# A change to a kernel

A Trainium2 kernel in raw Bass. Each change is traced through the code before it is run; then its result is given, and at the end why.

## The inputs

The reference program's inputs, by name, type and shape:

~~~text
dense_ctx: float32 [2048, 16]
ids: int32 [2048, 27]
tbl_0: float32 [1250, 128]
tbl_1: float32 [1250, 128]
tbl_2: float32 [125000, 128]
tbl_3: float32 [1250, 128]
tbl_4: float32 [1000, 128]
tbl_5: float32 [1000, 128]
tbl_6: float32 [12500, 128]
tbl_7: float32 [1250, 128]
tbl_8: float32 [1000, 128]
tbl_9: float32 [12500, 128]
tbl_10: float32 [1000, 128]
tbl_11: float32 [1000, 128]
tbl_12: float32 [12500, 128]
tbl_13: float32 [1250, 128]
tbl_14: float32 [1250, 128]
tbl_15: float32 [1250, 128]
tbl_16: float32 [12500, 128]
tbl_17: float32 [1000, 128]
tbl_18: float32 [12500, 128]
tbl_19: float32 [12500, 128]
tbl_20: float32 [1000, 128]
tbl_21: float32 [12500, 128]
tbl_22: float32 [1250, 128]
tbl_23: float32 [1000, 128]
tbl_24: float32 [1000, 128]
tbl_25: float32 [1000, 128]
tbl_26: float32 [12500, 128]
W_top1: float32 [367, 512]
b_top1: float32 [512]
W_top2: float32 [512, 256]
b_top2: float32 [256]
W_top3: float32 [256, 1]
~~~

## The kernel

This version passes the check below.

~~~python
import concourse.bass as bass
from concourse import mybir
from contextlib import ExitStack
import numpy as np
P = 128
FEATURES = 27
DIM = 128
DENSE = 16
MACRO = 2 * P
N_ONE_HOT = 11
GROUP = 4
def feature_order(table_rows):
    one_hot = sorted(range(len(table_rows)), key=lambda f: (table_rows[f], f))[:N_ONE_HOT]
    return [f for f in range(len(table_rows)) if f not in one_hot], one_hot
def pair_blocks():
    return [(1, 0, 8, 0, 8, 8), (1, 0, 16, 0, 8, 16), (1, 0, 24, 0, 2, 24), (3, 8, 4, 0, 4, 4), (6, 4, 2, 0, 2, 2),
            (13, 2, 1, 0, 1, 1), (26, 1, 0, 0, 1, 1)]
def pair_rows(order):
    rows = []
    for count, step, r0, c0, height, width in pair_blocks():
        for b in range(count):
            for r in range(height):
                for c in range(width):
                    j, i = order[b * step + r0 + r + 1], order[b * step + c0 + c]
                    rows.append(max(i, j) * (max(i, j) - 1) // 2 + min(i, j))
    assert sorted(rows) == list(range(FEATURES * (FEATURES - 1) // 2))
    return rows
def build(nc, dense_t, index_t, ids_t, tables, w1, b1, w2, b2, w3, out):
    f32, f32r, i32 = mybir.dt.float32, mybir.dt.float32r, mybir.dt.int32
    ALU, ACT = mybir.AluOpType, mybir.ActivationFunctionType
    gathered, one_hot = feature_order([t.shape[0] for t in tables])
    NG, NO = len(gathered), len(one_hot)
    MACROS = ids_t.shape[0]
    LAST = MACROS - 1
    TILES = 2 * MACROS
    ROWS_P = 125
    CHUNKS = [tables[f].shape[0] // ROWS_P for f in one_hot]
    WIDTHS = sorted(set(CHUNKS))
    HID1, HID2 = w2.shape
    NJ = FEATURES - 1
    BLOCK = 32
    QUADS = P // 4
    BANK = 512
    QB = QUADS // 2
    PAIRS = FEATURES * NJ // 2
    KC = 3
    K_PAIRS = PAIRS - 2 * P
    K_LAST = K_PAIRS + DENSE + 1
    N1, N2 = HID1 // P, HID2 // P
    TG = NG // GROUP
    RING = 2 * TG
    SLOTS = 3
    OHR = 8
    BANKS = 4
    GROUPS = [(k, 2) for k in range(0, NO - 1, 2)] + [(NO - 1, 1)]
    STEPS = [(k, n, c) for k, n in GROUPS for c in range(CHUNKS[k])]
    OPM = len(STEPS)
    FIRST_STEP = [STEPS.index((k, n, 0)) for k, n in GROUPS] + [OPM]
    assert NG == TG * GROUP and all(CHUNKS[k] == CHUNKS[k + n - 1] for k, n in GROUPS)
    assert all(tables[f].shape[0] == ROWS_P * c for f, c in zip(one_hot, CHUNKS)) and N2 == 2
    STAGE = [k % 4 for k in range(NO - 1)] + [3]
    STAGE_USE = [STAGE[:k].count(STAGE[k]) for k in range(NO)]
    bank_uses = [("look", 0, g) for g in range(4)]
    for m in range(MACROS):
        bank_uses += [("turn", 2 * m, g) for g in range(TG)] + [("look", m, 4), ("look", m, 5)]
        bank_uses += [("look", m + 1, g) for g in (0, 1) if m < LAST]
        bank_uses += [("turn", 2 * m + 1, g) for g in range(TG)]
        bank_uses += [("look", m + 1, g) for g in (2, 3) if m < LAST]
    use_of = {u: i for i, u in enumerate(bank_uses)}
    ctx = ExitStack()
    with ctx:
        def sb(name, shape, dt=f32):
            return ctx.enter_context(nc.sbuf_tensor(name, shape, dt))
        def sem(name):
            return ctx.enter_context(nc.semaphore(name))
        ident = sb("ident", [P, P])
        row_ids = {w: sb(f"row_ids{w}", [P, w]) for w in WIDTHS}
        table_hi = [sb(f"table_hi{k}", [P, CHUNKS[k], DIM], f32r) for k in range(NO)]
        table_lo = [sb(f"table_lo{k}", [P, CHUNKS[k], DIM], f32r) for k in range(NO)]
        index = sb("index", [P, TILES * NG], i32)
        rows = [sb(f"rows{r}", [P, GROUP * DIM]) for r in range(RING)]
        id_rows = sb("id_rows", [P, NO, MACRO], i32)
        hot = [sb(f"hot{s}", [P, 2, MACRO], f32r) for s in range(OHR)]
        emb = [sb(f"emb{s}", [P, QUADS, 4, FEATURES]) for s in range(SLOTS)]
        byj = sb("byj", [P, 2, NJ, BLOCK])
        feats = sb("feats", [P, 2, PAIRS])
        feats_t = sb("feats_t", [P, KC, MACRO])
        w1_sb = sb("w1_sb", [P, KC, HID1])
        w2_sb = sb("w2_sb", [P, N1, HID2])
        b2_sb = sb("b2_sb", [P, N2])
        w3_sb = sb("w3_sb", [P, N2])
        h1 = sb("h1", [P, N1, MACRO])
        h2 = sb("h2", [P, N2, MACRO])
        ones = sb("ones", [P, 1])
        weighed_h2 = sb("weighed_h2", [P, MACRO])
        y_row = sb("y_row", [1, MACRO])
        late_emb = emb[2][:, :, :, :].rearrange("p q s f -> p (q s f)")
        late_byj = byj[:, :, :, :].rearrange("p h j i -> p (h j i)")
        def stage(k):
            w = CHUNKS[k]
            free = late_byj[:, 0:w * DIM] if STAGE[k] == 3 else late_emb[:, STAGE[k] * 1024:STAGE[k] * 1024 + w * DIM]
            return free.rearrange("p (c d) -> p c d", c=w)
        look = [ctx.enter_context(nc.psum_tensor(f"look{i}", [P, BANK], f32)) for i in range(BANKS)]
        prod = ctx.enter_context(nc.psum_tensor("prod", [P, 2, BANK], f32))
        mlp = [ctx.enter_context(nc.psum_tensor(f"mlp{i}", [P, BANK], f32)) for i in range(2)]
        tail_banks = [[mlp[1], mlp[0], mlp[0], mlp[1]], [look[0], look[1], look[2], look[3]]]
        zeroed = sem("zeroed")
        consts_made = sem("consts_made")
        pads_set = sem("pads_set")
        weights_in = sem("weights_in")
        stage_in = [sem(f"stage_in{s}") for s in range(4)]
        hi_made = sem("hi_made")
        lo_made = sem("lo_made")
        index_in = sem("index_in")
        rows_in = [sem(f"rows_in{r}") for r in range(RING)]
        ids_in = [sem(f"ids_in{g}") for g in range(len(GROUPS))]
        hot_made = sem("hot_made")
        hot_used = sem("hot_used")
        turned_rows = sem("turned_rows")
        look_read = sem("look_read")
        prod_full = sem("prod_full")
        blocks_turned = sem("blocks_turned")
        pairs_packed = sem("pairs_packed")
        dense_in = sem("dense_in")
        turned_full, turned_read = sem("turned_full"), sem("turned_read")
        l1_full, l1_read = sem("l1_full"), sem("l1_read")
        l2_full, l2_read = sem("l2_full"), sem("l2_read")
        h2_half_weighed = sem("h2_half_weighed")
        h2_weighed = sem("h2_weighed")
        l3_full, l3_read = sem("l3_full"), sem("l3_read")
        y_out = sem("y_out")
        N_WEIGHTS = KC + 4
        block = ctx.enter_context(nc.Block())
        @block.sync
        def _(sp):
            def load_table(k):
                if STAGE_USE[k] > 0:
                    before = max(x for x in range(k) if STAGE[x] == STAGE[k])
                    sp.wait_ge(lo_made, before + 1)
                rows_of = tables[one_hot[k]].rearrange("(p c) d -> p c d", c=CHUNKS[k])
                for lo, hi in ((0, 112), (112, ROWS_P)):
                    sp.dma_start(stage(k)[lo:hi, :, :], rows_of[lo:hi, :, :]).then_inc(stage_in[STAGE[k]], 16)
            def load_ids(m, g):
                k, n = GROUPS[g]
                if m > 0:
                    sp.wait_ge(hot_made, (m - 1) * OPM + FIRST_STEP[g + 1])
                sp.dma_start(id_rows[:, k:k + n, :],
                             ids_t[m:m + 1, k:k + n, :].broadcast_to([P, n, MACRO])).then_inc(ids_in[g], 16)
            def load_weights():
                for c in range(KC):
                    n = P if c < KC - 1 else K_LAST - 1
                    sp.dma_start(w1_sb[0:n, c, :], w1[c * P:c * P + n, :]).then_inc(weights_in, 16)
                sp.dma_start(w1_sb[K_LAST - 1:K_LAST, KC - 1, :], b1).then_inc(weights_in, 16)
                sp.dma_start(w2_sb[:, :, :], w2.rearrange("(c p) n -> p c n", p=P)).then_inc(weights_in, 16)
                sp.dma_start(b2_sb[:, :], b2).then_inc(weights_in, 16)
                sp.dma_start(w3_sb[:, :], w3).then_inc(weights_in, 16)
            def store_y(u):
                sp.wait_ge(l3_read, u + 1)
                sp.dma_start(out[u * MACRO:(u + 1) * MACRO, :].rearrange("b o -> o b"),
                             y_row[0:1, :]).then_inc(y_out, 16)
            def store_last_y(h):
                sp.wait_ge(l3_read, LAST + h + 1)
                at = LAST * MACRO + h * P
                sp.dma_start(out[at:at + P, :].rearrange("b o -> o b"),
                             y_row[0:1, h * P:(h + 1) * P]).then_inc(y_out, 16)
            load_table(0)
            load_ids(0, 0)
            load_table(1)
            load_table(2)
            load_table(3)
            load_ids(0, 1)
            load_ids(0, 2)
            for k in range(4, NO):
                load_table(k)
                if k in (4, 6, 8):
                    load_ids(0, k // 2 + 1)
            load_weights()
            for m in range(1, MACROS):
                for g in range(len(GROUPS)):
                    load_ids(m, g)
                if m >= 3:
                    store_y(m - 3)
            store_y(LAST - 2)
            store_y(LAST - 1)
            store_last_y(0)
            store_last_y(1)
            sp.wait_ge(y_out, 16 * (MACROS + 1))
        @block.gpsimd
        def _(pool):
            nc.gpsimd.memset(ident[:, :], 0.0).then_inc(zeroed, 1)
            for w in WIDTHS:
                nc.gpsimd.iota(row_ids[w][:, :], pattern=[[1, w]], base=0, channel_multiplier=w,
                               allow_small_or_imprecise_dtypes=True).then_inc(consts_made, 1)
            pool.wait_ge(zeroed, 1)
            nc.gpsimd.affine_select(out=ident[:, :], in_=ident[:, :], compare_op=ALU.not_equal, fill=1.0,
                                    base=0, pattern=[[-1, P]], channel_multiplier=1).then_inc(consts_made, 1)
            pool.wait_ge(index_in, 16)
            for t in range(TILES):
                for g in range(TG):
                    r = (t * TG + g) % RING
                    if t >= 2:
                        pool.wait_ge(turned_rows, (t - 2) * TG + g + 1)
                    for i in range(GROUP):
                        f = gathered[g * GROUP + i]
                        at = t * NG + g * GROUP + i
                        nc.gpsimd.indirect_dma_start(
                            out=rows[r][:, i * DIM:(i + 1) * DIM], out_offset=None, in_=tables[f],
                            in_offset=bass.IndirectOffsetOnAxis(ap=index[:, at:at + 1], axis=0),
                        ).then_inc(rows_in[r], 16)
        @block.tensor
        def _(pe):
            pe.wait_ge(consts_made, len(WIDTHS) + 1)
            pe.wait_ge(pads_set, 3)
            def open_bank(use):
                i = use_of[use]
                if i >= BANKS:
                    pe.wait_ge(look_read, i - BANKS + 1)
                return look[i % BANKS]
            def turn_rows(t, first=0, last=TG):
                for g in range(first, last):
                    r = (t * TG + g) % RING
                    bank = open_bank(("turn", t, g))
                    pe.wait_ge(rows_in[r], 16 * GROUP * ((t * TG + g) // RING + 1))
                    for i in range(GROUP):
                        done = nc.tensor.transpose(bank[:, i * P:(i + 1) * P], rows[r][:, i * DIM:(i + 1) * DIM],
                                                   ident[:, :])
                    done.then_inc(turned_rows, 1)
            def look_up(m, g, t=None, quads=()):
                k, n = GROUPS[g]
                bank = open_bank(("look", m, g))
                if m == 0:
                    pe.wait_ge(lo_made, k + n)
                for c in range(CHUNKS[k]):
                    x = m * OPM + FIRST_STEP[g] + c
                    pe.wait_ge(hot_made, x + 1)
                    for i in range(n):
                        seen = hot[x % OHR][0:ROWS_P, i, :]
                        half = bank[:, i * MACRO:(i + 1) * MACRO]
                        nc.tensor.matmul(half, table_hi[k + i][0:ROWS_P, c, :], seen,
                                         start=(c == 0 and i == 0), stop=False, skip_group_check=True)
                        last = nc.tensor.matmul(half, table_lo[k + i][0:ROWS_P, c, :], seen,
                                                start=False, stop=(c == CHUNKS[k] - 1), skip_group_check=True)
                    last.then_inc(hot_used, 1)
                    if quads and quads[c + 1] > quads[c]:
                        products(t, quads[c], quads[c + 1])
            def products(t, lo, hi):
                if lo == 0:
                    pe.wait_ge(look_read, max(use_of["turn", t, TG - 1], use_of["look", t // 2, 5]) + 1)
                    if t > 0:
                        pe.wait_ge(blocks_turned, t)
                e = emb[t % SLOTS]
                for q in range(lo, hi):
                    bank = prod[:, q // QB, 0:NJ * QB].rearrange("p (j q) -> p j q", q=QB)
                    for s in range(4):
                        last = nc.tensor.matmul(bank[BLOCK * s:BLOCK * s + NJ, :, q % QB],
                                                e[:, q, s, 0:NJ], e[:, q, s, 1:FEATURES],
                                                start=True, stop=True, tile_position=(0, BLOCK * s))
                if hi == QUADS:
                    last.then_inc(prod_full, 1)
            def turn_chunk(c, h, bank, at):
                n = P if c < KC - 1 else K_PAIRS
                return nc.tensor.transpose(bank[0:n, at:at + P], feats[:, h, c * P:c * P + n], ident[:, :])
            def layer1_units(bank, at, n, lo, hi):
                for c in range(KC):
                    k = P if c < KC - 1 else K_LAST
                    done = nc.tensor.matmul(bank[:, at:at + hi - lo], w1_sb[0:k, c, n * P:(n + 1) * P],
                                            feats_t[0:k, c, lo:hi], start=(c == 0), stop=(c == KC - 1))
                return done
            def layer2_units(bank, at, n, lo, hi):
                for c in range(N1):
                    done = nc.tensor.matmul(bank[:, at:at + hi - lo], w2_sb[:, c, n * P:(n + 1) * P],
                                            h1[:, c, lo:hi], start=(c == 0), stop=(c == N1 - 1))
                return done
            def turn_feats(u):
                pe.wait_ge(pairs_packed, u + 1)
                if u > 0:
                    pe.wait_ge(l2_read, u)
                for c in (0, 1):
                    for h in range(2):
                        last = turn_chunk(c, h, mlp[0], c * MACRO + h * P)
                last.then_inc(turned_full, 1)
                if u > 0:
                    pe.wait_ge(l3_read, u)
                for h in range(2):
                    last = turn_chunk(2, h, mlp[1], h * P)
                last.then_inc(turned_full, 1)
            def layer1(u):
                pe.wait_ge(turned_read, u * 2 + 2)
                pe.wait_ge(dense_in, u * 16 + 16)
                if u == 0:
                    pe.wait_ge(weights_in, 16 * N_WEIGHTS)
                for n in range(N1):
                    last = layer1_units(mlp[n // 2], (n % 2) * MACRO, n, 0, MACRO)
                    if n % 2 == 1:
                        last.then_inc(l1_full, 1)
            def layer2(u):
                pe.wait_ge(l1_read, u * 2 + 2)
                for n in range(N2):
                    last = layer2_units(mlp[0], n * MACRO, n, 0, MACRO)
                last.then_inc(l2_full, 1)
            def layer3(u):
                pe.wait_ge(h2_weighed, u + 1)
                nc.tensor.matmul(mlp[1][0:1, 0:MACRO], ones[:, :], weighed_h2[:, :],
                                 start=True, stop=True).then_inc(l3_full, 1)
            def turn_tail(h):
                pe.wait_ge(pairs_packed, LAST + h + 1)
                for c in range(KC):
                    last = turn_chunk(c, h, tail_banks[h][0], c * P)
                last.then_inc(turned_full, 1)
            def layer1_tail(h):
                pe.wait_ge(turned_read, LAST * 2 + h + 1)
                if h == 0:
                    pe.wait_ge(dense_in, LAST * 16 + 16)
                    pe.wait_ge(l2_read, LAST)
                for n in range(N1):
                    last = layer1_units(tail_banks[h][1], n * P, n, h * P, (h + 1) * P)
                last.then_inc(l1_full, 1)
            def layer2_tail(h):
                pe.wait_ge(l1_read, LAST * 2 + h + 1)
                for n in range(N2):
                    last = layer2_units(tail_banks[h][2], n * P, n, h * P, (h + 1) * P)
                last.then_inc(l2_full, 1)
            def layer3_tail(h):
                pe.wait_ge(l2_read, LAST + h + 1)
                if h == 0:
                    pe.wait_ge(l3_read, LAST)
                for c in range(N2):
                    last = nc.tensor.matmul(tail_banks[h][3][0:1, 0:P], w3_sb[:, c:c + 1], h2[:, c, h * P:(h + 1) * P],
                                            start=(c == 0), stop=(c == N2 - 1))
                last.then_inc(l3_full, 1)
            FIRST_QUADS = (0, 0, 0, 0, 0, 4, 8, 12, 16)
            THEN_QUADS = (16, 18, 20, 22, 24, 26, 28, 30, 32)
            def macro(m):
                turn_rows(2 * m)
                look_up(m, 4)
                look_up(m, 5)
                if m > 1:
                    layer3(m - 2)
                if m < LAST:
                    look_up(m + 1, 0, 2 * m, FIRST_QUADS)
                if m > 0:
                    turn_feats(m - 1)
                if m < LAST:
                    look_up(m + 1, 1, 2 * m, THEN_QUADS)
                else:
                    products(2 * m, 0, QUADS)
                if m > 0:
                    layer1(m - 1)
                if m < LAST:
                    turn_rows(2 * m + 1)
                if m > 0:
                    layer2(m - 1)
                if m < LAST:
                    look_up(m + 1, 2, 2 * m + 1, FIRST_QUADS)
                    look_up(m + 1, 3, 2 * m + 1, THEN_QUADS)
            for g in range(4):
                look_up(0, g)
            for m in range(MACROS):
                macro(m)
            turn_rows(TILES - 1, 0, TG - 1)
            turn_tail(0)
            layer1_tail(0)
            layer3(LAST - 1)
            layer2_tail(0)
            turn_rows(TILES - 1, TG - 1, TG)
            layer3_tail(0)
            products(TILES - 1, 0, QUADS)
            turn_tail(1)
            layer1_tail(1)
            layer2_tail(1)
            layer3_tail(1)
        @block.scalar
        def _(act):
            def load_dense(u):
                if u > 0:
                    act.wait_ge(l1_full, u * 2)
                act.dma_start(feats_t[K_PAIRS:K_PAIRS + DENSE, KC - 1, :],
                              dense_t[:, u * MACRO:(u + 1) * MACRO]).then_inc(dense_in, 16)
            def round_table(k):
                act.wait_ge(stage_in[STAGE[k]], 32 * (STAGE_USE[k] + 1))
                nc.scalar.copy(table_hi[k][0:ROWS_P, :, :], stage(k)[0:ROWS_P, :, :]).then_inc(hi_made, 1)
            def copy_turned(t, first=0, last=TG):
                for g in range(first, last):
                    act.wait_ge(turned_rows, t * TG + g + 1)
                    nc.scalar.copy(emb[t % SLOTS][:, :, :, g * GROUP:(g + 1) * GROUP].rearrange("p q s f -> p f s q"),
                                   look[use_of["turn", t, g] % BANKS][:, :].rearrange("p (f s q) -> p f s q", s=4, q=QUADS)
                                   ).then_inc(look_read, 1)
            def copy_looked_up(m, g):
                k, n = GROUPS[g]
                act.wait_ge(hot_used, m * OPM + FIRST_STEP[g + 1])
                bank = look[use_of["look", m, g] % BANKS][:, 0:n * MACRO].rearrange("p (f b) -> p f b", f=n)
                for h in range(2):
                    done = nc.scalar.copy(
                        emb[(2 * m + h) % SLOTS][:, :, :, NG + k:NG + k + n].rearrange("p q s f -> p f s q"),
                        bank[:, :, h * P:(h + 1) * P].rearrange("p f (s q) -> p f s q", s=4))
                done.then_inc(look_read, 1)
            def relu1(u):
                for i in range(2):
                    act.wait_ge(l1_full, u * 2 + i + 1)
                    nc.scalar.activation(h1[:, 2 * i:2 * i + 2, :].rearrange("p n b -> p (n b)"),
                                         mlp[i][:, :], ACT.Relu).then_inc(l1_read, 1)
            def relu2(u):
                act.wait_ge(l2_full, u + 1)
                if u > 0:
                    act.wait_ge(h2_weighed, u)
                else:
                    act.wait_ge(weights_in, 16 * N_WEIGHTS)
                for n in range(N2):
                    done = nc.scalar.activation(h2[:, n, :], mlp[0][:, n * MACRO:(n + 1) * MACRO], ACT.Relu,
                                                bias=b2_sb[:, n:n + 1])
                done.then_inc(l2_read, 1)
            def relu1_tail(h):
                act.wait_ge(l1_full, LAST * 2 + h + 1)
                nc.scalar.activation(h1[:, :, h * P:(h + 1) * P],
                                     tail_banks[h][1][:, :].rearrange("p (n b) -> p n b", n=N1),
                                     ACT.Relu).then_inc(l1_read, 1)
            def relu2_tail(h):
                act.wait_ge(h2_weighed, LAST)
                act.wait_ge(l2_full, LAST + h + 1)
                for n in range(N2):
                    done = nc.scalar.activation(h2[:, n, h * P:(h + 1) * P], tail_banks[h][2][:, n * P:(n + 1) * P],
                                                ACT.Relu, bias=b2_sb[:, n:n + 1])
                done.then_inc(l2_read, 1)
            def macro(m):
                copy_turned(2 * m)
                copy_looked_up(m, 4)
                copy_looked_up(m, 5)
                if m < LAST:
                    act.wait_ge(prod_full, 2 * m + 1)
                    copy_looked_up(m + 1, 0)
                    copy_looked_up(m + 1, 1)
                if m > 0:
                    relu1(m - 1)
                    load_dense(m)
                if m < LAST:
                    copy_turned(2 * m + 1)
                if m > 0:
                    relu2(m - 1)
                if m < LAST:
                    copy_looked_up(m + 1, 2)
                    copy_looked_up(m + 1, 3)
            act.dma_start(index[:, :], index_t).then_inc(index_in, 16)
            act.wait_ge(pads_set, 3)
            load_dense(0)
            for k in range(4):
                round_table(k)
            for g in range(4):
                round_table(2 * g + 4)
                if 2 * g + 5 < NO:
                    round_table(2 * g + 5)
                copy_looked_up(0, g)
            for m in range(MACROS):
                macro(m)
            copy_turned(TILES - 1, 0, TG - 1)
            relu1_tail(0)
            relu2_tail(0)
            copy_turned(TILES - 1, TG - 1, TG)
            relu1_tail(1)
            relu2_tail(1)
        @block.vector
        def _(dve):
            nc.vector.memset(prod[:, :, :], 0.0).then_inc(pads_set, 1)
            nc.vector.memset(feats_t[96:P, KC - 1, :], 1.0).then_inc(pads_set, 1)
            nc.vector.memset(ones[:, :], 1.0).then_inc(pads_set, 1)
            dve.wait_ge(consts_made, len(WIDTHS) + 1)
            def make_rest(k):
                dve.wait_ge(hi_made, k + 1)
                nc.vector.tensor_tensor(table_lo[k][0:ROWS_P, :, :], stage(k)[0:ROWS_P, :, :],
                                        table_hi[k][0:ROWS_P, :, :].bitcast(f32), ALU.subtract).then_inc(lo_made, 1)
            def make_hot(m, g, first=0, last=None):
                k, n = GROUPS[g]
                if first == 0:
                    dve.wait_ge(ids_in[g], 16 * (m + 1))
                for c in range(first, CHUNKS[k] if last is None else last):
                    x = m * OPM + FIRST_STEP[g] + c
                    if x >= OHR:
                        dve.wait_ge(hot_used, x - OHR + 1)
                    nc.vector.tensor_scalar(hot[x % OHR][0:ROWS_P, 0:n, :], id_rows[0:ROWS_P, k:k + n, :],
                                            row_ids[CHUNKS[k]][0:ROWS_P, c:c + 1], None, ALU.is_equal
                                            ).then_inc(hot_made, 1)
            def copy_feats_t(u):
                dve.wait_ge(turned_full, u * 2 + 1)
                nc.vector.tensor_copy(feats_t[:, 0:2, :].rearrange("p c b -> p (c b)"), mlp[0][:, :]).then_inc(turned_read, 1)
                dve.wait_ge(turned_full, u * 2 + 2)
                nc.vector.tensor_copy(feats_t[0:K_PAIRS, 2, :], mlp[1][0:K_PAIRS, 0:MACRO]).then_inc(turned_read, 1)
            def copy_tail(h):
                dve.wait_ge(turned_full, LAST * 2 + h + 1)
                bank = tail_banks[h][0]
                nc.vector.tensor_copy(feats_t[:, 0:2, h * P:(h + 1) * P],
                                      bank[:, 0:2 * P].rearrange("p (c b) -> p c b", c=2))
                nc.vector.tensor_copy(feats_t[0:K_PAIRS, 2, h * P:(h + 1) * P],
                                      bank[0:K_PAIRS, 2 * P:3 * P]).then_inc(turned_read, 1)
            def turn_blocks(t):
                dve.wait_ge(prod_full, t + 1)
                if t >= 2:
                    dve.wait_ge(pairs_packed, t // 2)
                nc.vector.transpose(byj[:, t % 2, :, :],
                                    prod[:, :, 0:NJ * QB].rearrange("p b (j q) -> p j b q", q=QB)
                                    ).then_inc(blocks_turned, 1)
            def pack_pairs(m, lo, hi):
                dve.wait_ge(blocks_turned, 2 * m + hi)
                if m > 0:
                    dve.wait_ge(turned_full, 2 * m)
                cells = byj[:, lo:hi, :, :].rearrange("p h j i -> p h (j i)")
                to = 0
                for count, step, r0, c0, height, width in pair_blocks():
                    at, size = r0 * BLOCK + c0, count * height * width
                    if count == 1:
                        part = byj[:, lo:hi, r0:r0 + height, c0:c0 + width]
                        packed = feats[:, lo:hi, to:to + size].rearrange("p h (r c) -> p h r c", r=height)
                    elif height == 1:
                        part = cells[:, :, at:NJ * BLOCK:step * (BLOCK + 1)]
                        packed = feats[:, lo:hi, to:to + size]
                    else:
                        span = step * (BLOCK + 1)
                        part = cells[:, :, 0:count * span].rearrange("p h (b x) -> p h b x", x=span)
                        part = part[:, :, :, r0 * BLOCK:(r0 + height) * BLOCK]
                        part = part.rearrange("p h b (r i) -> p h b r i", i=BLOCK)[:, :, :, :, c0:c0 + width]
                        packed = feats[:, lo:hi, to:to + size].rearrange("p h (b r c) -> p h b r c", b=count, r=height)
                    done = nc.vector.tensor_copy(packed, part)
                    to += size
                done.then_inc(pairs_packed, 1)
            def weigh_h2(u):
                dve.wait_ge(l2_read, u + 1)
                if u > 0:
                    dve.wait_ge(l3_full, u)
                nc.vector.tensor_scalar(weighed_h2[:, :], h2[:, 0, :], w3_sb[:, 0:1], None, ALU.mult
                                        ).then_inc(h2_half_weighed, 1)
                dve.wait_ge(h2_half_weighed, u + 1)
                nc.vector.scalar_tensor_tensor(weighed_h2[:, :], h2[:, 1, :], w3_sb[:, 1:2], weighed_h2[:, :],
                                               ALU.mult, ALU.add).then_inc(h2_weighed, 1)
            def copy_y(u):
                dve.wait_ge(l3_full, u + 1)
                if u > 0:
                    dve.wait_ge(y_out, u * 16)
                nc.vector.tensor_copy(y_row[0:1, :], mlp[1][0:1, 0:MACRO]).then_inc(l3_read, 1)
            def copy_tail_y(h):
                dve.wait_ge(l3_full, LAST + h + 1)
                if h == 0:
                    dve.wait_ge(y_out, LAST * 16)
                nc.vector.tensor_copy(y_row[0:1, h * P:(h + 1) * P], tail_banks[h][3][0:1, 0:P]).then_inc(l3_read, 1)
            def macro(m):
                make_hot(m, 4, 6)
                make_hot(m, 5)
                if m > 0:
                    pack_pairs(m - 1, 0, 2)
                if m > 1:
                    copy_y(m - 2)
                if m == LAST:
                    return
                make_hot(m + 1, 0)
                make_hot(m + 1, 1, 0, 4)
                if m > 0:
                    copy_feats_t(m - 1)
                make_hot(m + 1, 1, 4)
                make_hot(m + 1, 2, 0, 6)
                turn_blocks(2 * m)
                make_hot(m + 1, 2, 6)
                make_hot(m + 1, 3, 0, 4)
                if m > 0:
                    weigh_h2(m - 1)
                make_hot(m + 1, 3, 4)
                make_hot(m + 1, 4, 0, 6)
                turn_blocks(2 * m + 1)
            for g in range(4):
                make_rest(2 * g)
                make_rest(2 * g + 1)
                make_hot(0, g)
            for k in range(8, NO):
                make_rest(k)
            make_hot(0, 4, 0, 6)
            for m in range(MACROS):
                macro(m)
            copy_feats_t(LAST - 1)
            turn_blocks(TILES - 2)
            pack_pairs(LAST, 0, 1)
            copy_tail(0)
            weigh_h2(LAST - 1)
            copy_y(LAST - 1)
            copy_tail_y(0)
            turn_blocks(TILES - 1)
            pack_pairs(LAST, 1, 2)
            copy_tail(1)
            copy_tail_y(1)
def kernel(**inputs):
    import concourse.bacc as bacc
    from concourse.bass_utils import run_bass_kernel_spmd
    nc = bacc.Bacc("TRN2", target_bir_lowering=False, num_devices=1)
    arrays = {}
    def give(name, array):
        array = np.ascontiguousarray(array)
        arrays[f"in_{name}"] = array
        return nc.dram_tensor(f"in_{name}", array.shape, mybir.dt.from_np(array.dtype), kind="ExternalInput").ap()
    tables = [np.asarray(inputs[f"tbl_{f}"]) for f in range(FEATURES)]
    gathered, one_hot = feature_order([t.shape[0] for t in tables])
    w1 = np.asarray(inputs["W_top1"])
    pairs = FEATURES * (FEATURES - 1) // 2
    rows = pair_rows(gathered + one_hot) + list(range(pairs, w1.shape[0]))
    ids = np.asarray(inputs["ids"])
    out = nc.dram_tensor("out_0", (ids.shape[0], 1), mybir.dt.float32, kind="ExternalOutput").ap()
    ids_t = ids[:, one_hot].reshape(-1, MACRO, len(one_hot)).transpose(0, 2, 1)
    index_t = ids[:, gathered].reshape(-1, P, len(gathered)).transpose(1, 0, 2).reshape(P, -1)
    build(nc, give("dense_t", np.asarray(inputs["dense_ctx"]).T), give("index_t", index_t), give("ids_t", ids_t),
          [give(f"tbl_{f}", t) for f, t in enumerate(tables)],
          give("w1", w1[rows]), give("b1", np.asarray(inputs["b_top1"]).reshape(1, -1)),
          give("w2", inputs["W_top2"]), give("b2", np.asarray(inputs["b_top2"]).reshape(-1, P).T),
          give("w3", np.asarray(inputs["W_top3"]).reshape(-1, P).T), out)
    return run_bass_kernel_spmd(nc, [arrays], core_ids=[0]).results[0]["out_0"]
~~~

## The check

Each version is built for the chip and then run in the instruction-level simulator with its race detector on. The run must end, and the outputs must be finite and agree with the reference within bounds. A version can fail by a data race, a semaphore race, a deadlock, NaN or inf, wrong values, a read of memory that it has not written, or a refusal by the build. The simulator fills memory that was never written with NaN and refuses most reads of bytes that still belong to an earlier tile. The race detector takes semaphore waits and drains, with what follows from them, as order. Queue order serves between TensorE's matmuls and transposes, except in the row-tile case below; on another engine it does not order a compute instruction's write after an earlier compute instruction's read, whatever the distance. It also counts as data races, when nothing orders them, two engines on one PSUM bank and 32-partition quadrant, reads included; two matmuls from different row tiles of one tiling mode into one bank and quadrant; and two Pool instructions in which different Q7 cores both read or both write the same 16 partitions, the cores being counted from each operand's start partition. A wait on an engine's compute instruction covers its earlier compute instructions. Most reads of SBUF or PSUM bytes last written under another tensor's name are refused, padding included.

## Change 1, to the kernel above

~~~diff
--- before.py
+++ after.py
@@ -51,6 +51,7 @@
     RING = 2 * TG
     SLOTS = 3
     OHR = 8
+    HOT_W = MACRO + 2
     BANKS = 4
     GROUPS = [(k, 2) for k in range(0, NO - 1, 2)] + [(NO - 1, 1)]
     STEPS = [(k, n, c) for k, n in GROUPS for c in range(CHUNKS[k])]
@@ -79,8 +80,8 @@
         table_lo = [sb(f"table_lo{k}", [P, CHUNKS[k], DIM], f32r) for k in range(NO)]
         index = sb("index", [P, TILES * NG], i32)
         rows = [sb(f"rows{r}", [P, GROUP * DIM]) for r in range(RING)]
-        id_rows = sb("id_rows", [P, NO, MACRO], i32)
-        hot = [sb(f"hot{s}", [P, 2, MACRO], f32r) for s in range(OHR)]
+        id_rows = [sb(f"id_rows{g}", [P, n * HOT_W], i32) for g, (k, n) in enumerate(GROUPS)]
+        hot = [sb(f"hot{s}", [P, 2 * HOT_W], f32r) for s in range(OHR)]
         emb = [sb(f"emb{s}", [P, QUADS, 4, FEATURES]) for s in range(SLOTS)]
         byj = sb("byj", [P, 2, NJ, BLOCK])
         feats = sb("feats", [P, 2, PAIRS])
@@ -144,7 +145,7 @@
                 k, n = GROUPS[g]
                 if m > 0:
                     sp.wait_ge(hot_made, (m - 1) * OPM + FIRST_STEP[g + 1])
-                sp.dma_start(id_rows[:, k:k + n, :],
+                sp.dma_start(id_rows[g][:, 0:n * MACRO].rearrange("p (f b) -> p f b", f=n),
                              ids_t[m:m + 1, k:k + n, :].broadcast_to([P, n, MACRO])).then_inc(ids_in[g], 16)
             def load_weights():
                 for c in range(KC):
@@ -234,7 +235,7 @@
                     x = m * OPM + FIRST_STEP[g] + c
                     pe.wait_ge(hot_made, x + 1)
                     for i in range(n):
-                        seen = hot[x % OHR][0:ROWS_P, i, :]
+                        seen = hot[x % OHR][0:ROWS_P, i * MACRO:(i + 1) * MACRO]
                         half = bank[:, i * MACRO:(i + 1) * MACRO]
                         nc.tensor.matmul(half, table_hi[k + i][0:ROWS_P, c, :], seen,
                                          start=(c == 0 and i == 0), stop=False, skip_group_check=True)
@@ -462,6 +463,8 @@
             nc.vector.memset(prod[:, :, :], 0.0).then_inc(pads_set, 1)
             nc.vector.memset(feats_t[96:P, KC - 1, :], 1.0).then_inc(pads_set, 1)
             nc.vector.memset(ones[:, :], 1.0).then_inc(pads_set, 1)
+            for g, (k, n) in enumerate(GROUPS):
+                nc.vector.memset(id_rows[g][:, n * MACRO:n * HOT_W], 0)
             dve.wait_ge(consts_made, len(WIDTHS) + 1)
             def make_rest(k):
                 dve.wait_ge(hi_made, k + 1)
@@ -475,7 +478,8 @@
                     x = m * OPM + FIRST_STEP[g] + c
                     if x >= OHR:
                         dve.wait_ge(hot_used, x - OHR + 1)
-                    nc.vector.tensor_scalar(hot[x % OHR][0:ROWS_P, 0:n, :], id_rows[0:ROWS_P, k:k + n, :],
+                    nc.vector.tensor_scalar(hot[x % OHR][0:ROWS_P, 0:n * HOT_W].rearrange("p (a b) -> p a b", a=3),
+                                            id_rows[g][0:ROWS_P, :],
                                             row_ids[CHUNKS[k]][0:ROWS_P, c:c + 1], None, ALU.is_equal
                                             ).then_inc(hot_made, 1)
             def copy_feats_t(u):
~~~

### Trace

1. The diff, hunk by hunk.
 - `HOT_W = MACRO + 2` is 258.
 - `id_rows` becomes six tensors of `[P, n * HOT_W]` i32: 516 columns for five groups, 258 for the last. `hot` becomes eight `[P, 516]` f32r tensors.
 - `load_ids` fills columns `0:n*MACRO` of `id_rows[g]`, viewed as `(f b)`.
 - `look_up` reads `hot` columns `i*MACRO:(i+1)*MACRO`.
 - Six Vector memsets zero `id_rows[g][:, n*MACRO:n*HOT_W]`, after the three `pads_set` memsets, with no increment.
 - `make_hot` writes `0:n*HOT_W` viewed with `a=3`, from the flat `id_rows[g][0:ROWS_P, :]`.

2. Column mapping. For n=2 the DMA puts feature 0 at 0..255, feature 1 at 256..511, and the pad is 512..515. The output view `(a b)` with a=3 is 3×172 = 516 contiguous elements in the same linear order; for n=1 it is 3×86 = 258. Element j of the ids goes to element j of `hot`. PE reads 0..255 and 256..511, exactly the two features. The pad becomes 0 or 1 in `hot` and no matmul reads it. Values close correctly.

3. Is the operand pair legal? Input is `[125, 516]`, output `[125, 3, 172]`: ranks differ and counts agree. The passing `turn_blocks` gives `nc.vector.transpose` a `[P, 26, 32]` output and a `[P, 26, 2, 16]` input, so rank equality is not universal, though that is another instruction. The Trainium skill's VectorE page ties the 2-port mode to outermost dims that are both even, or odd and equal; 3 against 516 is neither, so the instruction leaves the 2-port mode and no longer locks the port shared with GpSimd. The reshape has that evident purpose. Whether the builder demands equal shapes in `tensor_scalar` is not shown by the printed lines. Row scalar, dtype, partition start 0 and f32r output are as before.

4. Space. `hot` grows 8×16 = 128 bytes per partition and `id_rows` 11×8 = 88 bytes, 216 before any allocator padding. The exact total depends on the last group's chunk count and on `TILES`. The growth is small.

5. Who writes the bytes read? Columns 0..n*MACRO-1 come from the DMA under `ids_in[g]`. Columns n*MACRO..n*HOT_W-1 come only from the memset, under the same tensor name, for all 128 partitions. Nothing is unwritten if the memset is finished. DMA and memset touch disjoint columns, so those two need no order.

6. Is the reload of ids for m=1 still safe? `sp.wait_ge(hot_made, (m - 1) * OPM + FIRST_STEP[g + 1])` waits for the last `make_hot` of that group, whose reads are then done. At the last m the same formula applies with LAST-1. It closes; splitting the tensor removes neighbours only.

7. The `hot` ring. For x=8, slot 0, `dve.wait_ge(hot_used, 1)` comes first; a middle x=20 uses slot 4 and waits for 13. Pads have no other reader, and the write of the whole row is behind the matmuls that used the slot. No count changed, so no wait can starve: deadlock closes here.

8. Is the memset ordered before the first tensor_scalar that reads the pad? Both run on Vector. The memset `nc.vector.memset(id_rows[g][:, n * MACRO:n * HOT_W], 0)` increments nothing, so only a wait on a later Vector instruction or an explicit drain can cover it. The Vector stream is then: wait `consts_made`, `make_rest(0)`, `make_rest(1)`, `make_hot(0, 0)`.
 - `consts_made` comes from Pool, whose earlier work waits only on its own `zeroed`. No Vector memset is behind it.
 - `hi_made` 1 and 2 come from ACT, which passed `act.wait_ge(pads_set, 3)`. The third increment is the `ones` memset, which stands before the `id_rows` memsets, so it covers none of them.
 - `stage_in` 0 and 1 come from SP DMAs issued before any `lo_made` wait.
 - `ids_in[0]` at 16 comes from `load_ids(0, 0)`, issued right after `load_table(0)` with no wait on Vector.
 - For x = 0..7, `if x >= OHR` is false, so no `hot_used` wait exists.
 No chain of semaphores orders the write of `id_rows[0]` columns 512..515 before the read at x=0.

9. Does that close for the other groups? Groups 0..3 have eight chunks, since `THEN_QUADS` must reach 32 at c=7 and `FIRST_QUADS` 16. So g=1 begins at x=8 and waits `hot_used` 1; PE gave that after `pe.wait_ge(hot_made, 1)`, an instruction of Vector later than all six memsets. From g=1 on, the memsets are covered. Only `id_rows[0]` is exposed.

10. Could queue order on Vector stand in? The check takes waits and drains as order and grants queue order to TensorE. The Trainium skill's VectorE page says the implicit flush does not make a same-engine read after write safe, though it also measures that one intervening Vector op removes the staleness. Here five memsets and two subtractions intervene, but distance is not a semaphore. The passing kernel waits for such an own-engine dependency, as in `dve.wait_ge(h2_half_weighed, u + 1)`. How the detector treats a distant read after write is the one uncertainty.

11. Remaining neighbours. The memsets have disjoint outputs, so they do not conflict among themselves. `pads_set` still reaches 3 from the same three instructions. PSUM banks and PE streams are unchanged.

12. Weighing. Layout, counts and slots hold. The fault found is the unsignalled memset of `id_rows[0]` followed by `make_hot(0, 0)` on the same engine, unordered on every schedule. A refusal of the unequal shapes is possible but unsupported by the lines. The forecast is a data race on the pad columns, with a fair chance that the intervening Vector work satisfies the detector.

Verdict before the run: it fails with a data race (chance of passing: 39 in 100).

### Result

The version failed with a data race.

~~~text
RaceCondition: Single-core race (core 0)
READ(id_rows0) without proper synchronization with prior op WRITE(id_rows0) which is DVE instruction #4, but this READ is only synchronized with DVE instructions through #3.
Prior Instruction I-6079 : DVE Memset out=[dt.int32@id_rows0_set+512:[[516, 128], [1, 4]]] mode=Const constant=0 
Current Instruction I-6091 : DVE TensorScalarPtr wait:S[ids_in0]>=16 out=[dt.float32r@hot0_set:[[516, 125], [1, 516]]] in=[dt.int32@id_rows0_set:[[516, 125], [1, 516]], dt.float32@row_ids8_set:[[8, 125], [1, 1]]] op0=AluOpType.is_equal reverse0=False op1=AluOpType.bypass reverse1=False apply_transpose=False is_tensor_scalar_addr=False is_scalar_tensor_tensor=False is_tensor_tensor_scan=False negate_second_output=False  update:S[hot_made]++1
~~~

## Trying a fix

Step 8 found it: DVE instruction #4 is the first `id_rows` memset, and "through #3" ends at the `ones` memset, covered through ACT's `pads_set` wait and `hi_made`. The first `hot0` write reads pad offset 512. Putting `ones` last extends that cover to all six memsets.

~~~diff
--- before.py
+++ after.py
@@ -463,7 +463,7 @@
             nc.vector.memset(prod[:, :, :], 0.0).then_inc(pads_set, 1)
             nc.vector.memset(feats_t[96:P, KC - 1, :], 1.0).then_inc(pads_set, 1)
-            nc.vector.memset(ones[:, :], 1.0).then_inc(pads_set, 1)
             for g, (k, n) in enumerate(GROUPS):
                 nc.vector.memset(id_rows[g][:, n * MACRO:n * HOT_W], 0)
+            nc.vector.memset(ones[:, :], 1.0).then_inc(pads_set, 1)
             dve.wait_ge(consts_made, len(WIDTHS) + 1)
             def make_rest(k):
~~~

The third `pads_set` increment now follows all six pad memsets. ACT waits for 3 before it gives `hi_made`, and `make_rest(0)` waits for that before `make_hot(0, 0)`, so the pad reads are ordered. Counts and space are unchanged, and the moved memsets wait on nothing, so no deadlock arises. The message shows that the reshaped operands build. A later race hidden by the first remains the only risk, and a small one. Chance of passing: 92 in 100.

The patched version passed the check.

The run confirms that the reordered memsets satisfy the check; the patched version was not run on a chip. The patch cures the fault and keeps the change whole. PE and ACT, which read no `id_rows`, now also wait for six more memsets behind `pads_set`. Groups 1 to 5 were already covered by `hot_used`, so no other place needed mending, and no run tested their move alone.

## Why change 1 failed

The deciding rule comes from the check and the message: on Vector, a read after a write needs a wait or a drain, whatever work stands between them. Before the change `id_rows` had no pad, and each column that `make_hot` read came from a DMA, so `dve.wait_ge(ids_in[g], 16 * (m + 1))` alone ordered the read.

On a chip the result would not suffer, by the code: the pad reaches only `hot` columns 512 to 515, which no matmul reads. The VectorE page also measures that one intervening Vector op removes staleness, and seven stand between. A chip was not run.

The trace in hindsight. Step 8 decided it. Step 3 is false: "3 against 516 is neither, so the instruction leaves the 2-port mode". The message shows the emitted output as `[1, 516]`, merged, against an input of `[1, 516]`: both even, so by the VectorE page's conditions the 2-port mode is not excluded, and the reshape's evident purpose is not met by these lines. The patched version keeps both operands as they are. Step 3's doubt about unequal ranks is settled: the build accepted the operands. Step 10's open question is settled too: five memsets and two subtractions do not count as order for the detector. Step 9's chunk count rests on the lengths of the quad tuples; `row_ids8` in the message confirms eight for group 0.

To carry over. When a Vector instruction reads bytes that an earlier Vector instruction wrote, such as padding filled by a memset, trace the reader's waits back to an increment on a Vector compute instruction at or after that write, or find a drain between the two; an earlier increment, such as the third `pads_set` in the failing version, does not cover it.
